# Early turn of head 0's row maxima, and one common beat order for all four phases

A Trainium2 kernel in raw Bass, reviewed for correctness before it was run.

## The reference

~~~python
import numpy as np
import jax
import jax.numpy as jnp
def _softmax(x, axis=-1):
    return jax.nn.softmax(x, axis=axis)
def _gelu(x):
    return jax.nn.gelu(x, approximate=True)
def _silu(x):
    return jax.nn.silu(x)
def _sigmoid(x):
    return jax.nn.sigmoid(x)
def _layernorm(x, axis=-1, eps=1e-05):
    m = jnp.mean(x, axis=axis, keepdims=True)
    v = jnp.var(x, axis=axis, keepdims=True)
    return (x - m) / jnp.sqrt(v + eps)
def _scatter_add(tgt, idx, src, axis=0):
    return tgt.at[idx].add(src)
def _segment_sum(src, seg, n):
    return jax.ops.segment_sum(src, seg, n)
kernel_name = 'mk_recurrent_d1_jaxref_r4_6f8e87'
def setup_inputs(seed: int=0):
    np.random.seed(seed)
    _w = jnp.asarray
    def _L0_attn_setup():
        import jax, jax.numpy as jnp
        import numpy as np
        B, N, H = (1, 1024, 512)
        NH, HD = (16, H // 16)
        WINDOW = 1024
        EPS = 1e-06
        THETA = 10000.0
        NEG = -1e+30
        def rmsnorm(x, w):
            var = jnp.mean(jnp.square(x.astype(jnp.float32)), axis=-1, keepdims=True)
            return (x * jax.lax.rsqrt(var + EPS)).astype(w.dtype) * w
        def rotate_half(x):
            x1, x2 = (x[..., :x.shape[-1] // 2], x[..., x.shape[-1] // 2:])
            return jnp.concatenate((-x2, x1), axis=-1)
        key = jax.random.key(seed)
        k1, k2, k3 = jax.random.split(key, 3)
        x = jax.random.normal(k1, (B, N, H), dtype=jnp.float32)
        w_qkv = jax.random.normal(k2, (H, 3 * H), dtype=jnp.float32) * (1.0 / np.sqrt(H))
        w_out = jax.random.normal(k3, (H, H), dtype=jnp.float32) * (1.0 / np.sqrt(H))
        q_gamma = jnp.ones((HD,), dtype=jnp.float32)
        k_gamma = jnp.ones((HD,), dtype=jnp.float32)
        return {'x': x, 'w_qkv': w_qkv, 'w_out': w_out, 'q_gamma': q_gamma, 'k_gamma': k_gamma}
    _L0_attn_in = _L0_attn_setup()
    def _L0_ffn_setup():
        import jax, jax.numpy as jnp
        import numpy as np
        DIM = 512
        HID = 1408
        ZERO_POINT = 128.0
        def _qlinear(x, wq, scale):
            W = (wq.astype(jnp.float32) - ZERO_POINT) * scale[:, None]
            return jnp.einsum('bsd,hd->bsh', x, W)
        key = jax.random.key(seed)
        ks = jax.random.split(key, 7)
        B, S = (4, 512)
        sg = jax.random.uniform(ks[1], (HID,)) * (0.02 / np.sqrt(DIM)) + 0.0001
        su = jax.random.uniform(ks[3], (HID,)) * (0.02 / np.sqrt(DIM)) + 0.0001
        sd = jax.random.uniform(ks[5], (DIM,)) * (0.02 / np.sqrt(HID)) + 0.0001
        return {'x': jax.random.normal(ks[0], (B, S, DIM), dtype=jnp.float32), 'wq_gate': jax.random.randint(ks[2], (HID, DIM), 0, 64, dtype=jnp.int32), 's_gate': sg, 'wq_up': jax.random.randint(ks[4], (HID, DIM), 0, 64, dtype=jnp.int32), 's_up': su, 'wq_down': jax.random.randint(ks[6], (DIM, HID), 0, 64, dtype=jnp.int32), 's_down': sd}
    _L0_ffn_in = _L0_ffn_setup()
    _d = {'L0_attn_x': _L0_attn_in['x'], 'L0_attn_w_qkv': _L0_attn_in['w_qkv'], 'L0_attn_w_out': _L0_attn_in['w_out'], 'L0_attn_q_gamma': _L0_attn_in['q_gamma'], 'L0_attn_k_gamma': _L0_attn_in['k_gamma'], 'L0_ffn_wq_gate': _L0_ffn_in['wq_gate'], 'L0_ffn_s_gate': _L0_ffn_in['s_gate'], 'L0_ffn_wq_up': _L0_ffn_in['wq_up'], 'L0_ffn_s_up': _L0_ffn_in['s_up'], 'L0_ffn_wq_down': _L0_ffn_in['wq_down'], 'L0_ffn_s_down': _L0_ffn_in['s_down']}
    _x0 = _d['L0_attn_x']
    _d['L0_attn_x'] = jax.random.normal(jax.random.fold_in(jax.random.key(seed), 1), (4, 512, 512), dtype=_x0.dtype)
    del _x0
    return _d
def reference(L0_attn_x, L0_attn_w_qkv, L0_attn_w_out, L0_attn_q_gamma, L0_attn_k_gamma, L0_ffn_wq_gate, L0_ffn_s_gate, L0_ffn_wq_up, L0_ffn_s_up, L0_ffn_wq_down, L0_ffn_s_down):
    def _L0_attn_ref(x, w_qkv, w_out, q_gamma, k_gamma):
        import jax, jax.numpy as jnp
        import numpy as np
        B, N, H = (1, 1024, 512)
        NH, HD = (16, H // 16)
        WINDOW = 1024
        EPS = 1e-06
        THETA = 10000.0
        NEG = -1e+30
        def rmsnorm(x, w):
            var = jnp.mean(jnp.square(x.astype(jnp.float32)), axis=-1, keepdims=True)
            return (x * jax.lax.rsqrt(var + EPS)).astype(w.dtype) * w
        def rotate_half(x):
            x1, x2 = (x[..., :x.shape[-1] // 2], x[..., x.shape[-1] // 2:])
            return jnp.concatenate((-x2, x1), axis=-1)
        b, n, _ = x.shape
        qkv = jnp.einsum('bnh,hm->bnm', x, w_qkv)
        q, k, v = jnp.split(qkv, 3, axis=-1)
        q = q.reshape(b, n, NH, HD).transpose(0, 2, 1, 3)
        k = k.reshape(b, n, NH, HD).transpose(0, 2, 1, 3)
        v = v.reshape(b, n, NH, HD).transpose(0, 2, 1, 3)
        q = rmsnorm(q, q_gamma)
        k = rmsnorm(k, k_gamma)
        inv_freq = 1.0 / THETA ** (jnp.arange(0, HD, 2, dtype=jnp.float32) / HD)
        t = jnp.arange(n, dtype=jnp.float32)
        freqs = t[:, None] * inv_freq[None, :]
        emb = jnp.concatenate((freqs, freqs), axis=-1)
        cos = jnp.cos(emb)[None, None, :, :]
        sin = jnp.sin(emb)[None, None, :, :]
        q = q * cos + rotate_half(q) * sin
        k = k * cos + rotate_half(k) * sin
        kv_len = k.shape[-2]
        q_idx = jnp.arange(n)[:, None] + (kv_len - n)
        k_idx = jnp.arange(kv_len)[None, :]
        mask = (q_idx >= k_idx) & (q_idx - k_idx <= WINDOW)
        scores = jnp.einsum('bhqd,bhkd->bhqk', q, k) / np.sqrt(HD)
        scores = jnp.where(mask[None, None, :, :], scores, NEG)
        attn = jax.nn.softmax(scores, axis=-1)
        out = jnp.einsum('bhqk,bhkd->bhqd', attn, v)
        out = out.transpose(0, 2, 1, 3).reshape(b, n, H)
        return jnp.einsum('bnh,hm->bnm', out, w_out)
    def _L0_ffn_ref(x, wq_gate, s_gate, wq_up, s_up, wq_down, s_down):
        import jax, jax.numpy as jnp
        import numpy as np
        DIM = 512
        HID = 1408
        ZERO_POINT = 128.0
        def _qlinear(x, wq, scale):
            W = (wq.astype(jnp.float32) - ZERO_POINT) * scale[:, None]
            return jnp.einsum('bsd,hd->bsh', x, W)
        gate = _qlinear(x, wq_gate, s_gate)
        gate = jax.nn.silu(gate)
        up = _qlinear(x, wq_up, s_up)
        return _qlinear(gate * up, wq_down, s_down)
    x = L0_attn_x
    xn = _layernorm(x, axis=-1)
    s = _L0_attn_ref(xn, L0_attn_w_qkv, L0_attn_w_out, L0_attn_q_gamma, L0_attn_k_gamma)
    g = _silu(_L0_ffn_ref(xn, L0_ffn_wq_gate, L0_ffn_s_gate, L0_ffn_wq_up, L0_ffn_s_up, L0_ffn_wq_down, L0_ffn_s_down))
    x = x + s * g
    return x
_drawn_inputs = setup_inputs
def setup_inputs(seed=0):
    import zlib
    import numpy as np
    out = dict(_drawn_inputs(seed))
    spreads = {'L0_attn_q_gamma': (1.0, 0.6), 'L0_attn_k_gamma': (1.0, 0.6)}
    factors = {'L0_attn_w_qkv': 8.0,
     'L0_attn_w_out': 8.0,
     'L0_ffn_s_gate': 8.0,
     'L0_ffn_s_up': 8.0,
     'L0_ffn_s_down': 8.0}
    for name, (base, spread) in spreads.items():
        noise = np.random.default_rng([zlib.crc32(name.encode()), seed]).standard_normal(out[name].shape)
        drawn = base * np.exp(spread * noise) if base else spread * noise
        out[name] = jnp.asarray(drawn.astype(out[name].dtype))
    for name, factor in factors.items():
        out[name] = (out[name] * factor).astype(out[name].dtype)
    return out
~~~

## The kernel before

This version passed the check below.

Parts that the change does not touch are left out, as marked.

~~~python
from contextlib import ExitStack
import numpy as np
import concourse.bass as bass
from concourse import mybir
ALU = mybir.AluOpType
ACT = mybir.ActivationFunctionType
AX = mybir.AxisListType
F32 = mybir.dt.float32
F32R = mybir.dt.float32r
BF16 = mybir.dt.bfloat16
I32 = mybir.dt.int32
B, N, H = 4, 512, 512
NH = 16
HD = H // NH
P = 128
TB = N // P
KT = H // P
G = 4
HG = NH // G
GC = HG * HD
HID = 1408
MT = HID // P
LN_EPS, RMS_EPS, THETA, NEG, ZERO = 1e-5, 1e-6, 10000.0, -1e30, 128.0
SCALE = 1.0 / float(np.sqrt(HD))
VW = 2 * HD + 1
KS = 3 * HD
VR = 4
ST_OPS = [[(0, 0, 512)], [(1, 0, 384), (3, 384, 128)], [(2, 0, 256)]]
SM_OPS = [[(0, 1, 2, 3)], [(0, 1), (2, 3)], [(0,), (1,), (2,), (3,)], [(0,), (1,), (2,), (3,)]]
SM_BASE = [sum(len(o) for o in SM_OPS[:t]) for t in range(TB)]
SM_UNIT = sum(len(o) for o in SM_OPS)
NOP = len(ST_OPS)
ST_W = [sum(o[2] for o in ops) for ops in ST_OPS]
ST_AT = [sum(ST_W[:e]) for e in range(NOP)]
UO = HG * NOP
def wait(eng, sem, value):
    if isinstance(value, int) and value <= 0:
        return
    eng.wait_ge(sem, value)
def wait_slot(eng, sem, n, pos, ring=2):
    value = n - pos if pos < ring - 1 else n - ring + 1
    if isinstance(value, int) and value <= 0:
        return
    eng.wait_ge(sem, value)
def build(nc, x, w_qkv, w_out, q_gamma, k_gamma, w_gate, s_gate, w_up, s_up, w_down, s_down,
          cos_tab, sin_tab, ident, ident_b, mask_s, mask_t, s_dram, rd_dram, xnt_dram, out):
    top = ExitStack()
    with top:
        def sem(name):
            return top.enter_context(nc.semaphore(name))
        def tiles(stack):
            def sb(name, shape, dt=F32):
                return stack.enter_context(nc.sbuf_tensor(name, shape, dt))
            return sb
        psum = [top.enter_context(nc.psum_tensor(f"bank{n}", [P, 512], F32)) for n in range(8)]
        QKV_PS, X_PS, W_PS, ST_PS, PV_PS = psum[0:2], psum[2:4], psum[4], psum[5:7], psum[7]
        GU_PS, DN_PS = psum[0:4], psum[4:8]
# ... lines 58 to 64 left out
        xnt_l = sb("xnt_l", [P, KT, N], F32R)
        idf = sb("idf", [P, P])
        idr = sb("idr", [P, P], F32R)
        idb = sb("idb", [P, P], BF16)
# ... lines 69 to 83 left out
        ra = sb("ra", [P, 2, 2, HG, HD])
        rb = sb("rb", [P, 2, 2, HG, HD])
        ctab, stab = rb[:, 0, 0], rb[:, 0, 1]
        qp = sb("qp", [P, 2, 2 * GC])
        tt = sb("tt", [P, 2, HG, 6, HD], F32R)
        qst = sb("qst", [P, 2, HG, N], F32R)
        kst = sb("kst", [P, 2, HG, N], F32R)
        va = sb("va", [P, VR, TB, HG, VW], F32R)
        mx = sb("mx", [P, HG * TB])
        mrow = sb("mrow", [HG * TB, P], F32R)
        den16 = sb("den16", [P, HG * TB])
        rd16 = sb("rd16", [P, HG * TB])
        with ExitStack() as early:
            stage = tiles(early)("stage", [P, KT, G * 3 * GC + H])
        pf = sb("pf", [P, sum(ST_W)])
        ph = sb("ph", [P, sum(ST_W)], F32R)
        pl = sb("pl", [P, sum(ST_W)], F32R)
        oraw = sb("oraw", [VW, HG, N])
        oh = sb("oh", [P, N])
# ... lines 103 to 130 left out
        x_in = [sem(f"x_in{t}") for t in range(TB)]
        ln_s, ln_a, ln_v, ln_r = sem("ln_s"), sem("ln_a"), sem("ln_v"), sem("ln_r")
        xn_ok, xt_full, xt_hi, xt_lo = sem("xn_ok"), sem("xt_full"), sem("xt_hi"), sem("xt_lo")
        xs_out = sem("xs_out")
        qkv_full, sq_ok, vh_ok, ss_ok, rr_ok = (sem(n) for n in ("qkv_full", "sq_ok", "vh_ok", "ss_ok", "rr_ok"))
        qn_ok, vl_ok, rope_ok, qp_ok = (sem(n) for n in ("qn_ok", "vl_ok", "rope_ok", "qp_ok"))
        th_ok, tl_ok, tq_full, tk_full = (sem(n) for n in ("th_ok", "tl_ok", "tq_full", "tk_full"))
        tq_ev, tk_ev = sem("tq_ev"), sem("tk_ev")
        sm_full, sm_ok, mt_full, mt_ok, m_in = (sem(n) for n in ("sm_full", "sm_ok", "mt_full", "mt_ok", "m_in"))
        st_full, p_ok, pl_ok, pv_ok, o_ev = (sem(n) for n in ("st_full", "p_ok", "pl_ok", "pv_ok", "o_ev"))
        og_in, d_in, rd_ok, rd_out, rb_in = (sem(n) for n in ("og_in", "d_in", "rd_ok", "rd_out", "rb_in"))
        os_ok, on_ok, onh_ok, onl_ok = (sem(n) for n in ("os_ok", "on_ok", "onh_ok", "onl_ok"))
        wo_full, s_ev = sem("wo_full"), sem("s_ev")
        s_out = [sem("s_out0"), sem("s_out1")]
        a_act, a_dve, a_pool = sem("a_act"), sem("a_dve"), sem("a_pool")
        ws_in = [sem("ws_in0"), sem("ws_in1")]
        wc_ok, wd_ok, c2_in = sem("wc_ok"), sem("wd_ok"), sem("c2_in")
        xb_in = [sem("xb_in0"), sem("xb_in1")]
        gu_full, gs_ok, hf_ok, hh_ok, hl_ok = (sem(n) for n in ("gu_full", "gs_ok", "hf_ok", "hh_ok", "hl_ok"))
# ... lines 150 to 153 left out
        def run_beats(eng, beat):
            for c in range(-8, 8):
                beat(0, c)
            with eng.Fori(0, B - 1) as r:
                for c in range(8, 24):
                    beat(r, c)
            for c in range(8, 25):
                beat(B - 1, c)
        def there(index, count):
            return not isinstance(index, int) or 0 <= index < count
        SM_A, SM_B, SM_C = [(0,), (0,), (0,), (0, 1)], [(), (1,), (1,), (2, 3)], [(), (), (2, 3), ()]
        NB = B * G * TB
        def at(c, first):
            d, t = divmod(c - first, 16)
            return (d, t) if t < TB else (0, None)
        def sm_count(r, c):
            return SM_UNIT * 4 * r + SM_UNIT * (c // 4) + SM_BASE[c % 4]
        @block.sync
        def _(sp):
            def load_x(b, t):
                sp.dma_start(xr[:, t, :], x[b, t * P:(t + 1) * P, :]
                             if isinstance(b, int) else
                             x[bass.ds(b, 1), t * P:(t + 1) * P, :].rearrange("o p d -> (o p) d")
                             ).then_inc(x_in[t], 16)
            load_x(0, 0)
            load_x(0, 1)
            sp.dma_start(idf[:], ident).then_inc(c_in, 16)
            sp.dma_start(stage[:, :, 0:3 * GC], w_qkv[:, :, 0:3 * GC]).then_inc(w_in[0], 16)
            load_x(0, 2)
# ... lines 183 to 204 left out
            def beat(r, c):
                if c == 8 and there(r + 1, B):
                    turned = sp.snap(4 * (r + 1))
                    wait(sp, xt_full, turned)
                    for t in range(TB):
                        load_x(r + 1, t)
                if there(16 * r + c - 1, NB):
                    i, h = 4 * r + (c - 1) // 4, (c - 1) % 4
                    gather(i, h)
                    if h == HG - 1:
                        den_out(i)
                        den_in(i)
                d, t = at(c, 9)
                if t == TB - 1 and there(r + 1 + d, B):
                    nb = r + 1 + d
                    wait(sp, xt_hi, 4 * nb + 4)
                    wait(sp, xt_lo, 4 * nb + 4)
                    for n, t_ in ((0, xnt_h), (1, xnt_l)):
                        dst = xnt_dram[n, nb] if isinstance(nb, int) else \
                            xnt_dram[n, bass.ds(nb, 1)].rearrange("o p k n -> (o p) k n")
                        sp.dma_start(dst, t_[:].bitcast(F32)).then_inc(xs_out, 16)
# ... lines 226 to 232 left out
            sp.wait_ge(xs_out, 32 * B)
            def load_xb(b, par):
                for n, t in ((0, xb_h), (1, xb_l)):
                    src = xnt_dram[n, b] if isinstance(b, int) else \
                        xnt_dram[n, bass.ds(b, 1)].rearrange("o p k n -> (o p) k n")
                    sp.dma_start(t[:, par].bitcast(F32), src).then_inc(xb_in[par], 16)
            load_xb(0, 0)
            for m in range(MT):
# ... lines 241 to 282 left out
        def _(pool):
            pool.memset(kst[KS:KS + 1, :, :, :].bitcast(F32), 1.0).then_inc(ones_ok, 1)
            pool.wait_ge(ones_ok, 1)
            pool.memset(half[:], -0.5).then_inc(ones_ok, 1)
# ... lines 287 to 289 left out
            for a in range(2):
                for t in range(TB):
                    pool.tensor_tensor(cg[:, t, a, :], ctab[:, t, :], gam[:, a, :], ALU.mult).then_inc(tab_ok, 1)
                    for lo, hi in ((0, HD // 2), (HD // 2, 0)):
                        pool.tensor_tensor(sg[:, t, a, lo:lo + HD // 2], stab[:, t, lo:lo + HD // 2],
                                           gam[:, a, hi:hi + HD // 2], ALU.mult).then_inc(tab_ok, 1)
            pool.wait_ge(tab_ok, 2 * TB * 3)
            def rstd_block(b, t):
# ... lines 298 to 319 left out
            def norm(i):
                wait(pool, os_ok, i + 1)
                wait(pool, rb_in, 16 * (i + 1))
                pool.tensor_tensor(oh[:], oh[:], rdb[:], ALU.mult).then_inc(on_ok, 1)
            def beat(r, c):
                j, k = 16 * r + c, c % 4
# ... lines 326 to 339 left out
        def _(act):
# ... lines 341 to 344 left out
            def split_w(g):
                act.wait_ge(w_in[g], 16)
                if g < G:
                    cols = slice(g * 3 * GC, (g + 1) * 3 * GC)
                    act.activation(wq_h[:, :, cols], stage[:, :, cols], ACT.Copy).then_inc(w_hi, 1)
                else:
                    act.activation(wo_h[:], stage[:, :, G * 3 * GC:], ACT.Copy).then_inc(w_hi, 1)
            def xt_high(b, t):
                n = 4 * b + t
# ... lines 354 to 357 left out
                act.activation(xnt_h[:, :, t * P:(t + 1) * P], W_PS[:].rearrange("p (k n) -> p k n", k=KT),
                               ACT.Copy).then_inc(xt_hi, 1)
            def square(n, s, v, t):
                wait(act, qkv_full, n + 1)
# ... lines 362 to 365 left out
                act.activation(va[:, v, t, :, 0:HD],
                               QKV_PS[s][:, 2 * GC:3 * GC].rearrange("p (h d) -> p h d", d=HD),
                               ACT.Copy).then_inc(vh_ok, 1)
            def t_high(n, s):
                wait(act, qp_ok, n + 1)
                wait(act, tk_full, n - 1)
                v = qp[:, s, :].rearrange("p (a h d) -> p h a d", a=2, h=HG)
                act.activation(tt[:, s, :, 0:4:3, :], v, ACT.Copy)
                act.activation(tt[:, s, :, 1:6:4, :], v, ACT.Copy).then_inc(th_ok, 1)
            def q_evac(n, par, t):
                if t == 0:
                    wait(act, st_full, NOP * (n - 5) + 1)
                wait(act, tq_full, n + 1)
                act.activation(qst[0:KS, par, :, t * P:(t + 1) * P],
                               W_PS[0:KS, :].rearrange("p (h n) -> p h n", h=HG), ACT.Copy).then_inc(tq_ev, 1)
            def k_evac(n, par, t):
                wait(act, tk_full, n + 1)
                act.activation(kst[0:KS, par, :, t * P:(t + 1) * P],
                               W_PS[0:KS, :].rearrange("p (h n) -> p h n", h=HG), ACT.Copy).then_inc(tk_ev, 1)
            def exps(j, c, e):
                w, tile = ST_W[e], slice(ST_AT[e], ST_AT[e] + ST_W[e])
                bank = ST_PS[(NOP * c + e) % 2]
                n = NOP * j + e
                wait(act, st_full, n + 1)
                wait(act, pv_ok, n - NOP + 1)
                act.activation(pf[:, tile], bank[:, 0:w], ACT.Exp, scale=SCALE)
                act.activation(ph[:, tile], bank[:, 0:w], ACT.Exp, scale=SCALE).then_inc(p_ok, 1)
            def o_evac(j, i, h):
                wait(act, pv_ok, NOP * (j + 1))
                if h == 0:
                    wait(act, og_in, 16 * 2 * HG * i)
                    wait(act, d_in, 16 * i)
                act.activation(oraw[:, h, :], PV_PS[0:VW, :], ACT.Copy).then_inc(o_ev, 1)
            def o_high(i, g):
                wait(act, on_ok, i + 1)
                if g == 0:
                    wait(act, wo_full, i)
                act.activation(on_h[:, g, :], oh[:], ACT.Copy).then_inc(onh_ok, 1)
            def m_evac(i, par):
                wait(act, mt_full, i + 1)
                wait(act, m_in, 16 * i)
                act.activation(mrow[:], ST_PS[0][0:HG * TB, 0:P], ACT.Copy, scale=-1.0).then_inc(mt_ok, 1)
                wait(act, mt_ok, i + 1)
                act.dma_start(qst[KS:KS + 1, par, :, :].bitcast(F32).rearrange(
                    "o h (t n) -> o (h t) n", t=TB), mrow[:].bitcast(F32)).then_inc(m_in, 16)
            def s_evac(b, t):
                n = 4 * b + t
                wait(act, wo_full, n + 1)
                wait(act, s_out[t % 2], 16 * (2 * b + t // 2 + 1))
                act.activation(s_sb[:, t % 2, :], W_PS[:], ACT.Copy).then_inc(s_ev, 1)
                wait(act, s_ev, n + 1)
                dst = s_dram[b, t * P:(t + 1) * P, :] if isinstance(b, int) else \
                    s_dram[bass.ds(b, 1), t * P:(t + 1) * P, :].rearrange("o p d -> (o p) d")
                act.dma_start(dst, s_sb[:, t % 2, :]).then_inc(s_out[t % 2], 16)
            def beat(r, c):
                j, k = 16 * r + c, c % 4
                attend, turned = there(j, NB), there(j + 5, NB)
                if c == 0 and isinstance(r, int) and r == 0:
                    act.wait_ge(w_lo, G + 1)
                def scores_out():
                    d, t = at(c, 20)
                    if t is not None and there(r + d, B):
                        s_evac(r + d, t)
                def q_out():
                    if turned:
                        q_evac(j + 5, (c + 5) // 4 % 2, (c + 5) % 4)
                def o_out():
                    if there(j - 1, NB):
                        o_evac(j - 1, 4 * r + (c - 1) // 4, (c - 1) % 4)
                def xn_out():
                    d, t = at(c, 9)
                    if t is not None and there(r + 1 + d, B):
                        xt_high(r + 1 + d, t)
                if turned:
                    t_high(j + 5, (c + 5) % 2)
                if k == 0:
                    xn_out()
                    o_out()
                    scores_out()
                    q_out()
                if attend:
                    exps(j, c, 0)
                if k:
                    xn_out()
                if k == 3 and there(4 * r + (c - 7) // 4, B * G):
                    o_high(4 * r + (c - 7) // 4, (c - 7) // 4 % 4)
                if attend:
                    exps(j, c, 1)
                if k:
                    scores_out()
                    q_out()
                    o_out()
                if attend:
                    exps(j, c, 2)
                if k == 3 and there(j + 4, NB):
                    m_evac(4 * r + (c + 4) // 4, (c + 4) // 4 % 2)
                if turned:
                    k_evac(j + 5, (c + 5) // 4 % 2, (c + 5) % 4)
                if there(j + 7, NB):
                    square(j + 7, (c + 7) % 2, (c + 7) // 4 % VR, (c + 7) % 4)
                if isinstance(r, int) and r == 0 and -6 <= c <= -3:
# ... lines 467 to 473 left out
            def gate(b, m):
# ... lines 475 to 477 left out
                act.activation(gs[:, GP(m), :], GU_PS[2 * GP(m)][:], ACT.Silu,
                               scale=sgu[:, 0, m:m + 1]).then_inc(gs_ok, 1)
            def high(b, m):
                n = MT * b + m
                wait(act, hf_ok, n + 1)
                if m == 0:
                    wait(act, dn_full, 4 * b)
                act.activation(ht_h[:, m, :], hf[:, GP(m), :], ACT.Copy).then_inc(hh_ok, 1)
            def outer(b, t):
                n = 4 * b + t
# ... lines 488 to 505 left out
        def _(dve):
            dve.wait_ge(c_in, 16 * 8)
            dve.tensor_copy(idr[:], idf[:]).then_inc(idr_ok, 1)
            def split_w(g):
                dve.wait_ge(w_hi, g + 1)
                if g < G:
                    cols = slice(g * 3 * GC, (g + 1) * 3 * GC)
                    dve.tensor_tensor(wq_l[:, :, cols], stage[:, :, cols], wq_h[:, :, cols].bitcast(F32),
                                      ALU.subtract).then_inc(w_lo, 1)
                else:
                    dve.tensor_tensor(wo_l[:], stage[:, :, G * 3 * GC:], wo_h[:].bitcast(F32),
                                      ALU.subtract).then_inc(w_lo, 1)
            def ln_stats(b, t):
# ... lines 519 to 525 left out
                wait(dve, ln_a, n + 1)
                dve.tensor_scalar(ve[:, s, 0:1], mv[:, s, 1:2], LN_EPS, None, ALU.add).then_inc(ln_v, 1)
            def ln_apply(b, t):
                n = 4 * b + t
                s = t % 2
                wait(dve, ln_r, n + 1)
                dve.tensor_scalar(xr[:, t, :], xr[:, t, :], mv[:, s, 0:1], rstd[:, s, 0:1],
                                  ALU.subtract, ALU.mult).then_inc(xn_ok, 1)
            def xt_low(b, t):
                n = 4 * b + t
                wait(dve, xt_hi, n + 1)
# ... lines 537 to 543 left out
            def unit_rms(n, s, v, t):
# ... lines 545 to 547 left out
                dve.tensor_tensor(qn[:, s].rearrange("p a h d -> p (a h) d"),
                                  QKV_PS[s][:, 0:2 * GC].rearrange("p (h d) -> p h d", d=HD),
                                  rr[:, s, :].rearrange("p (h o) -> p h o", o=1).to_broadcast([P, 2 * HG, HD]),
                                  ALU.mult).then_inc(qn_ok, 1)
                dve.tensor_tensor(va[:, v, t, :, HD:2 * HD],
                                  QKV_PS[s][:, 2 * GC:3 * GC].rearrange("p (h d) -> p h d", d=HD),
# ... lines 554 to 560 left out
            def t_low(n, s):
                wait(dve, th_ok, n + 1)
                dve.tensor_tensor(tt[:, s, :, 2:5:2, :], qp[:, s, :].rearrange("p (a h d) -> p h a d", a=2, h=HG),
                                  tt[:, s, :, 0:4:3, :].bitcast(F32), ALU.subtract).then_inc(tl_ok, 1)
            def p_low(j, e):
                tile = slice(ST_AT[e], ST_AT[e] + ST_W[e])
                wait(dve, p_ok, NOP * j + e + 1)
                dve.tensor_tensor(pl[:, tile], pf[:, tile], ph[:, tile].bitcast(F32),
                                  ALU.subtract).then_inc(pl_ok, 1)
            def maxima(r, c, ops):
                qb, w = c % 4, (c % 4 + 1) * P
                for o in ops:
                    if o >= len(SM_OPS[qb]):
                        continue
                    heads = SM_OPS[qb][o]
                    if qb == 0 and o == 0:
                        wait(dve, mt_full, 4 * r + c // 4)
                    wait(dve, sm_full, sm_count(r, c) + o + 1)
                    h0 = heads[0]
                    dve.tensor_reduce(mx[:].rearrange("p (h t) -> p h t", t=TB)[:, h0:h0 + len(heads), qb],
                                      X_PS[(sm_count(0, c) + o) % 2][:, 0:len(heads) * w].rearrange(
                                          "p (h n) -> p h n", n=w), AX.X, ALU.max).then_inc(sm_ok, 1)
            def recip(i):
                wait(dve, d_in, 16 * (i + 1))
                wait(dve, rd_out, 16 * i)
                dve.reciprocal(rd16[:], den16[:]).then_inc(rd_ok, 1)
            def o_low(i, g):
                wait(dve, onh_ok, i + 1)
                dve.tensor_tensor(on_l[:, g, :], oh[:], on_h[:, g, :].bitcast(F32),
                                  ALU.subtract).then_inc(onl_ok, 1)
            def beat(r, c):
                j, k = 16 * r + c, c % 4
                attend, mxs, rms = there(j, NB), there(j + 4, NB), there(j + 6, NB)
                if rms:
                    squares(j + 6, (c + 6) % 2)
                d_x, t_x = at(c, 9)
                xn_on = t_x is not None and there(r + 1 + d_x, B)
                d, t = at(c, 8)
                if k == 0 and xn_on:
                    xt_low(r + 1 + d_x, t_x)
                if there(j + 5, NB):
                    t_low(j + 5, (c + 5) % 2)
                if mxs:
                    maxima(r, c + 4, SM_A[k])
                if attend and k:
                    p_low(j, 0)
                if k and xn_on:
                    xt_low(r + 1 + d_x, t_x)
                if rms:
                    unit_rms(j + 6, (c + 6) % 2, (c + 6) // 4 % VR, (c + 6) % 4)
                if mxs:
                    maxima(r, c + 4, SM_B[k])
                if attend and k == 0:
                    p_low(j, 0)
                if t is not None and there(r + 1 + d, B):
                    ln_stats(r + 1 + d, t)
                if attend:
                    p_low(j, 1)
                if k == 1 and there(4 * r + (c - 5) // 4, B * G):
                    recip(4 * r + (c - 5) // 4)
                if k == 3 and there(4 * r + (c - 7) // 4, B * G):
                    o_low(4 * r + (c - 7) // 4, (c - 7) // 4 % 4)
                if mxs:
                    maxima(r, c + 4, SM_C[k])
                if rms:
                    rope_sum(j + 6, (c + 6) % 2)
                if attend:
                    p_low(j, 2)
                if t is not None and there(r + 1 + d, B):
                    ln_apply(r + 1 + d, t)
                if isinstance(r, int) and r == 0 and -6 <= c <= -3:
# ... lines 632 to 639 left out
            for m in range(MT):
                dve.wait_ge(ws_in[m % 2], 16 * (m // 2 + 1))
                dve.tensor_scalar(wgu[:, m], wst[:, m % 2, :].rearrange("p (k n) -> p k n", k=KT), -ZERO, None,
                                  ALU.add).then_inc(wc_ok, 1)
            def down_weights():
                for q in range(MT):
                    n = MT + q
                    dve.wait_ge(ws_in[n % 2], 16 * (n // 2 + 1))
                    dve.tensor_scalar(wd[:, q, :], wst[:, n % 2, 0:H], -ZERO, None, ALU.add).then_inc(wc_ok, 1)
            def hidden(b, m, s):
                n = MT * b + m
# ... lines 651 to 653 left out
                dve.scalar_tensor_tensor(hf[:, s, :], GU_PS[2 * s + 1][:], sgu[:, 1, m:m + 1], gs[:, s, :],
                                         ALU.mult, ALU.mult).then_inc(hf_ok, 1)
            def low(b, m, s):
                n = MT * b + m
# ... lines 658 to 660 left out
            def scaled(b, t):
                n = 4 * b + t
                wait(dve, dn_full, n + 1)
                wait_slot(dve, g_ok, n, t)
                dve.tensor_tensor(yt[:, t % 2, :], DN_PS[t][:], sdb[:], ALU.mult).then_inc(y_ok, 1)
            def finish(b, t):
                n = 4 * b + t
# ... lines 668 to 670 left out
                wait(dve, r_out[s], 16 * (2 * b + t // 2))
                dve.tensor_tensor(res[:, s, :], gt[:, s, :], xs[:, s, 1, :], ALU.mult).then_inc(sgx_ok, 1)
                wait(dve, sgx_ok, n + 1)
                dve.tensor_tensor(res[:, s, :], res[:, s, :], xs[:, s, 0, :], ALU.add).then_inc(res_ok, 1)
# ... lines 675 to 691 left out
        def _(pe):
# ... lines 693 to 695 left out
            def xn_turn(n_, b, t):
# ... lines 697 to 700 left out
                for k in range(KT):
                    op = pe.transpose(W_PS[:, k * P:(k + 1) * P], xr[:, t, k * P:(k + 1) * P], idf[:])
                op.then_inc(xt_full, 1)
            def project(r, c, half_):
                n, g, t, s = 16 * r + c, c // 4 % 4, c % 4, c % 2
                if half_ == 0:
# ... lines 707 to 716 left out
                todo = [(x_, w_, k) for x_, w_ in ((xnt_h, wq_h), (xnt_l, wq_h), (xnt_h, wq_l)) for k in range(KT)]
                m = len(todo) // 2
                for a, (x_, w_, k) in list(enumerate(todo))[half_ * m:half_ * m + m]:
                    op = pe.matmul(QKV_PS[s][:, 0:3 * GC], x_[:, k, t * P:(t + 1) * P], w_[:, k, cols],
                                   start=(a == 0), stop=(a == len(todo) - 1))
                if half_:
                    op.then_inc(qkv_full, 1)
            def turn(r, c, a):
                n, s = 16 * r + c, c % 2
                wait(pe, tl_ok, n + 1)
                wait(pe, tq_ev if a else tk_ev, n + a)
                for h in range(HG):
                    op = pe.transpose(W_PS[0:KS, h * P:(h + 1) * P].bitcast(F32R),
                                      tt[:, s, h, 3 * a:3 * a + 3, :].rearrange("p c d -> p (c d)"), idr[:])
                op.then_inc((tq_full, tk_full)[a], 1)
            def scores_t(r, c, e):
                n, par, h = NOP * (16 * r + c) + e, c // 4 % 2, c % 4
                if h == 0 and e == 0:
                    wait(pe, m_in, 16 * (4 * r + c // 4 + 1))
                wait(pe, p_ok, n - 1)
                bank = ST_PS[(NOP * c + e) % 2]
                for j, c0, w in ST_OPS[e]:
                    pe.matmul(bank[:, c0:c0 + w], kst[0:KS + 1, par, h, j * P:(j + 1) * P],
                              qst[0:KS + 1, par, h, j * P:N], start=True, stop=False)
                    op = pe.matmul(bank[:, c0:c0 + P], idb[:], msk_t[:], start=False, stop=True)
                op.then_inc(st_full, 1)
            def p_v(r, c, e):
                j_, v, h = 16 * r + c, c // 4 % VR, c % 4
                wait(pe, pl_ok, NOP * j_ + e + 1)
# ... lines 746 to 749 left out
                for j, c0, w in ST_OPS[e]:
                    a = ST_AT[e] + c0
                    for part in (ph, pl):
                        op = pe.matmul(PV_PS[0:VW, j * P:N], va[:, v, j, h, :], part[:, a:a + w],
                                       start=(j == 0 and part is ph), stop=(j == 2 and part is pl))
                op.then_inc(pv_ok, 1)
            def maxima(r, c, ops):
                n, par, qb, w = 16 * r + c, c // 4 % 2, c % 4, (c % 4 + 1) * P
                for o in ops:
                    if o >= len(SM_OPS[qb]):
                        continue
                    if o == 0:
                        wait(pe, tq_ev, n + 1)
                        wait(pe, tk_ev, n + 1)
                    wait(pe, sm_ok, sm_count(r, c) + o - 1)
                    bank = X_PS[(sm_count(0, c) + o) % 2]
                    for a, h in enumerate(SM_OPS[qb][o]):
                        pe.matmul(bank[:, a * w:(a + 1) * w], qst[0:KS, par, h, qb * P:(qb + 1) * P],
                                  kst[0:KS, par, h, 0:w], start=True, stop=False)
                        op = pe.matmul(bank[:, (a + 1) * w - P:(a + 1) * w], idb[:], msk_s[:], start=False, stop=True)
                    op.then_inc(sm_full, 1)
            def max_turn(r, c):
                wait(pe, sm_ok, sm_count(r, c + 1))
                wait(pe, p_ok, NOP * (16 * r + c - 4) + 2)
                pe.transpose(ST_PS[0][0:HG * TB, 0:P], mx[:], idf[:]).then_inc(mt_full, 1)
            def out_proj(b, t, part):
                if t == 0 and part == 0:
                    wait(pe, onl_ok, 4 * b + 4)
                todo = [(o_, w_, g) for o_, w_ in ((on_h, wo_h), (on_l, wo_h), (on_h, wo_l)) for g in range(G)]
                m = len(todo) // 3
                for a, (o_, w_, g) in list(enumerate(todo))[part * m:part * m + m]:
                    op = pe.matmul(W_PS[:], o_[:, g, t * P:(t + 1) * P], w_[:, g, :],
                                   start=(a == 0), stop=(a == len(todo) - 1))
                if part == 2:
                    op.then_inc(wo_full, 1)
            def beat(r, c):
                j, k = 16 * r + c, c % 4
                attend, mxs, proj = there(j, NB), there(j + 4, NB), there(j + 7, NB)
                turned, before = there(j + 5, NB), there(j - 1, NB)
                d_o, t_o = at(c, 20)
                d_x, t_x = at(c, 9)
                def turn_q():
                    if turned:
                        if t_o is not None and there(r + d_o, B):
                            wait(pe, s_ev, 4 * (r + d_o) + t_o + 1)
                        if t_x is not None and there(r + 1 + d_x, B):
                            wait(pe, xt_lo, 4 * (r + 1 + d_x) + t_x + 1)
                        turn(r, c + 5, 0)
                def turn_k():
                    if turned:
                        turn(r, c + 5, 1)
                def w_bank(part):
                    if t_o is not None and there(r + d_o, B):
                        out_proj(r + d_o, t_o, part)
                    if part == 1 and t_x is not None and there(r + 1 + d_x, B):
                        xn_turn(j + 4, r + 1 + d_x, t_x)
                if k:
                    if attend:
                        scores_t(r, c, 0)
                    if mxs:
                        maxima(r, c + 4, SM_A[k])
                    w_bank(1)
                    if attend:
                        scores_t(r, c, 1)
                    if before:
                        p_v(r, c - 1, 1)
                    w_bank(2)
                    if proj and t_x is None:
                        project(r, c + 7, 0)
                    turn_q()
                    if proj and t_x is not None:
                        project(r, c + 7, 0)
                    if mxs:
                        maxima(r, c + 4, SM_B[k])
                    if before:
                        p_v(r, c - 1, 2)
                    if attend:
                        scores_t(r, c, 2)
                    if proj:
                        project(r, c + 7, 1)
                    turn_k()
                    if mxs:
                        maxima(r, c + 4, SM_C[k])
                    if k == 3 and mxs:
                        max_turn(r, c + 4)
                else:
                    if before:
                        p_v(r, c - 1, 1)
                    w_bank(1)
                    if proj and t_x is None:
                        project(r, c + 7, 0)
                    if before:
                        p_v(r, c - 1, 2)
                    if mxs:
                        maxima(r, c + 4, SM_A[k])
                    w_bank(2)
                    if proj and t_x is not None:
                        project(r, c + 7, 0)
                    turn_q()
                    if attend:
                        scores_t(r, c, 0)
                        scores_t(r, c, 1)
                    if proj:
                        project(r, c + 7, 1)
                    turn_k()
                    if attend:
                        scores_t(r, c, 2)
                if attend:
                    p_v(r, c, 0)
                d, t = at(c, 19)
                if t is not None and there(r + d, B):
                    wait(pe, tk_ev, min(j + 6, NB) if isinstance(j, int) else j + 6)
                    if not turned:
                        wait(pe, s_ev, 4 * (r + d) + t)
                    out_proj(r + d, t, 0)
            run_beats(pe, beat)
            pe.wait_ge(s_ev, 4 * B)
            def gate_up(b, par, m, s):
                n = MT * b + m
                wait(pe, wc_ok, m + 1)
                wait_slot(pe, hf_ok, n, m)
                for a in range(2):
                    todo = [(x_, k) for x_ in (xb_h, xb_l) for k in range(KT)]
                    for j, (x_, k) in enumerate(todo):
                        op = pe.matmul(GU_PS[2 * s + a][:], wgu[:, m, k, a * P:(a + 1) * P], x_[:, par, k, :],
                                       start=(j == 0), stop=(j == len(todo) - 1))
                op.then_inc(gu_full, 1)
            def down(b, t):
# ... lines 878 to 881 left out
                for m in range(MT):
                    if t == 0:
                        wait(pe, hl_ok, MT * b + m + 1)
                    for h_ in (ht_h, ht_l):
                        op = pe.matmul(DN_PS[t][:], h_[:, m, t * P:(t + 1) * P], wd[:, m, :],
                                       start=(m == 0 and h_ is ht_h), stop=(m == MT - 1 and h_ is ht_l))
                op.then_inc(dn_full, 1)
            with pe.Fori(0, B // 2) as bb:
# ... lines 890 to 896 left out
def kernel(L0_attn_x, L0_attn_w_qkv, L0_attn_w_out, L0_attn_q_gamma, L0_attn_k_gamma,
# ... lines 898 to 903 left out
    inv = (1.0 / np.float32(THETA) ** (np.arange(0, HD, 2, dtype=np.float32) / np.float32(HD))).astype(np.float32)
    ang = np.arange(N, dtype=np.float32)[:, None] * inv[None, :]
    ang = np.concatenate([ang, ang], -1)
    sign = np.where(np.arange(HD) < HD // 2, -1.0, 1.0)
# ... lines 908 to 932 left out
    d = {k: nc.dram_tensor(k, a.shape, mybir.dt.from_np(a.dtype), kind="ExternalInput").ap()
         for k, a in arrays.items()}
    s_dram = nc.dram_tensor("s_dram", (B, N, H), F32, kind="Internal").ap()
    rd_dram = nc.dram_tensor("rd_dram", (1, HG * N), F32, kind="Internal").ap()
    xnt_dram = nc.dram_tensor("xnt_dram", (2, B, P, KT, N), F32, kind="Internal").ap()
    out = nc.dram_tensor("out", (B, N, H), F32, kind="ExternalOutput").ap()
# ... lines 939 to 944 left out
~~~

## The change

The change lets the first head of each group start its scores before the maxima of all four heads have been turned. A `TURN` step in the last query block transposes head 0's maxima through an `X_PS` bank, DVE negates them into `mrow0`, and a separate DMA guarded by `m0_in` puts them in the bias row of `qst`. The other twelve rows keep the old route through `max_turn`, `m_evac` and `m_in`. With head 0's wait shortened, the special ordering for `k == 0` on PE, ACT and DVE is dropped and every beat runs the same sequence.

~~~diff
--- before.py
+++ after.py
@@ -25,9 +25,10 @@
 VW = 2 * HD + 1
 KS = 3 * HD
 VR = 4
 ST_OPS = [[(0, 0, 512)], [(1, 0, 384), (3, 384, 128)], [(2, 0, 256)]]
-SM_OPS = [[(0, 1, 2, 3)], [(0, 1), (2, 3)], [(0,), (1,), (2,), (3,)], [(0,), (1,), (2,), (3,)]]
+TURN = ()
+SM_OPS = [[(0, 1, 2, 3)], [(0, 1), (2, 3)], [(0,), (1,), (2,), (3,)], [(0,), (1,), (2,), TURN, (3,)]]
 SM_BASE = [sum(len(o) for o in SM_OPS[:t]) for t in range(TB)]
 SM_UNIT = sum(len(o) for o in SM_OPS)
 NOP = len(ST_OPS)
 ST_W = [sum(o[2] for o in ops) for ops in ST_OPS]
@@ -89,9 +90,10 @@
         qst = sb("qst", [P, 2, HG, N], F32R)
         kst = sb("kst", [P, 2, HG, N], F32R)
         va = sb("va", [P, VR, TB, HG, VW], F32R)
         mx = sb("mx", [P, HG * TB])
-        mrow = sb("mrow", [HG * TB, P], F32R)
+        mrow0 = sb("mrow0", [TB, P], F32R)
+        mrow = sb("mrow", [(HG - 1) * TB, P], F32R)
         den16 = sb("den16", [P, HG * TB])
         rd16 = sb("rd16", [P, HG * TB])
         with ExitStack() as early:
             stage = tiles(early)("stage", [P, KT, G * 3 * GC + H])
@@ -136,8 +138,9 @@
         qn_ok, vl_ok, rope_ok, qp_ok = (sem(n) for n in ("qn_ok", "vl_ok", "rope_ok", "qp_ok"))
         th_ok, tl_ok, tq_full, tk_full = (sem(n) for n in ("th_ok", "tl_ok", "tq_full", "tk_full"))
         tq_ev, tk_ev = sem("tq_ev"), sem("tk_ev")
         sm_full, sm_ok, mt_full, mt_ok, m_in = (sem(n) for n in ("sm_full", "sm_ok", "mt_full", "mt_ok", "m_in"))
+        m0_in = sem("m0_in")
         st_full, p_ok, pl_ok, pv_ok, o_ev = (sem(n) for n in ("st_full", "p_ok", "pl_ok", "pv_ok", "o_ev"))
         og_in, d_in, rd_ok, rd_out, rb_in = (sem(n) for n in ("og_in", "d_in", "rd_ok", "rd_out", "rb_in"))
         os_ok, on_ok, onh_ok, onl_ok = (sem(n) for n in ("os_ok", "on_ok", "onh_ok", "onl_ok"))
         wo_full, s_ev = sem("wo_full"), sem("s_ev")
@@ -160,9 +163,9 @@
             for c in range(8, 25):
                 beat(B - 1, c)
         def there(index, count):
             return not isinstance(index, int) or 0 <= index < count
-        SM_A, SM_B, SM_C = [(0,), (0,), (0,), (0, 1)], [(), (1,), (1,), (2, 3)], [(), (), (2, 3), ()]
+        SM_A, SM_B, SM_C = [(0,), (0,), (0,), (0, 1)], [(), (1,), (1,), (2, 3)], [(), (), (2, 3), (4,)]
         NB = B * G * TB
         def at(c, first):
             d, t = divmod(c - first, 16)
             return (d, t) if t < TB else (0, None)
@@ -403,12 +406,16 @@
                 act.activation(on_h[:, g, :], oh[:], ACT.Copy).then_inc(onh_ok, 1)
             def m_evac(i, par):
                 wait(act, mt_full, i + 1)
                 wait(act, m_in, 16 * i)
-                act.activation(mrow[:], ST_PS[0][0:HG * TB, 0:P], ACT.Copy, scale=-1.0).then_inc(mt_ok, 1)
+                act.activation(mrow[:], ST_PS[0][0:(HG - 1) * TB, 0:P], ACT.Copy, scale=-1.0).then_inc(mt_ok, 1)
                 wait(act, mt_ok, i + 1)
-                act.dma_start(qst[KS:KS + 1, par, :, :].bitcast(F32).rearrange(
+                act.dma_start(qst[KS:KS + 1, par, 1:HG, :].bitcast(F32).rearrange(
                     "o h (t n) -> o (h t) n", t=TB), mrow[:].bitcast(F32)).then_inc(m_in, 16)
+            def m0_out(r, c, par):
+                wait(act, sm_ok, sm_count(r, c) + 4)
+                act.dma_start(qst[KS:KS + 1, par, 0:1, :].bitcast(F32).rearrange(
+                    "o h (t n) -> o (h t) n", t=TB), mrow0[:].bitcast(F32)).then_inc(m0_in, 16)
             def s_evac(b, t):
                 n = 4 * b + t
                 wait(act, wo_full, n + 1)
                 wait(act, s_out[t % 2], 16 * (2 * b + t // 2 + 1))
@@ -437,25 +444,20 @@
                     if t is not None and there(r + 1 + d, B):
                         xt_high(r + 1 + d, t)
                 if turned:
                     t_high(j + 5, (c + 5) % 2)
-                if k == 0:
-                    xn_out()
-                    o_out()
-                    scores_out()
-                    q_out()
                 if attend:
                     exps(j, c, 0)
-                if k:
-                    xn_out()
+                xn_out()
+                if attend:
+                    exps(j, c, 1)
+                scores_out()
                 if k == 3 and there(4 * r + (c - 7) // 4, B * G):
                     o_high(4 * r + (c - 7) // 4, (c - 7) // 4 % 4)
-                if attend:
-                    exps(j, c, 1)
-                if k:
-                    scores_out()
-                    q_out()
-                    o_out()
+                q_out()
+                o_out()
+                if k == 3 and there(j + 4, NB):
+                    m0_out(r, c + 4, (c + 4) // 4 % 2)
                 if attend:
                     exps(j, c, 2)
                 if k == 3 and there(j + 4, NB):
                     m_evac(4 * r + (c + 4) // 4, (c + 4) // 4 % 2)
@@ -575,11 +577,16 @@
                     heads = SM_OPS[qb][o]
                     if qb == 0 and o == 0:
                         wait(dve, mt_full, 4 * r + c // 4)
                     wait(dve, sm_full, sm_count(r, c) + o + 1)
+                    bank = X_PS[(sm_count(0, c) + o) % 2]
+                    if heads == TURN:
+                        wait(dve, m0_in, 16 * (4 * r + c // 4))
+                        dve.tensor_scalar(mrow0[:], bank[0:TB, 0:P], -1.0, None, ALU.mult).then_inc(sm_ok, 1)
+                        continue
                     h0 = heads[0]
                     dve.tensor_reduce(mx[:].rearrange("p (h t) -> p h t", t=TB)[:, h0:h0 + len(heads), qb],
-                                      X_PS[(sm_count(0, c) + o) % 2][:, 0:len(heads) * w].rearrange(
+                                      bank[:, 0:len(heads) * w].rearrange(
                                           "p (h n) -> p h n", n=w), AX.X, ALU.max).then_inc(sm_ok, 1)
             def recip(i):
                 wait(dve, d_in, 16 * (i + 1))
                 wait(dve, rd_out, 16 * i)
@@ -592,27 +599,22 @@
                 j, k = 16 * r + c, c % 4
                 attend, mxs, rms = there(j, NB), there(j + 4, NB), there(j + 6, NB)
                 if rms:
                     squares(j + 6, (c + 6) % 2)
-                d_x, t_x = at(c, 9)
-                xn_on = t_x is not None and there(r + 1 + d_x, B)
-                d, t = at(c, 8)
-                if k == 0 and xn_on:
-                    xt_low(r + 1 + d_x, t_x)
                 if there(j + 5, NB):
                     t_low(j + 5, (c + 5) % 2)
                 if mxs:
                     maxima(r, c + 4, SM_A[k])
-                if attend and k:
+                if attend:
                     p_low(j, 0)
-                if k and xn_on:
-                    xt_low(r + 1 + d_x, t_x)
+                d, t = at(c, 9)
+                if t is not None and there(r + 1 + d, B):
+                    xt_low(r + 1 + d, t)
                 if rms:
                     unit_rms(j + 6, (c + 6) % 2, (c + 6) // 4 % VR, (c + 6) % 4)
                 if mxs:
                     maxima(r, c + 4, SM_B[k])
-                if attend and k == 0:
-                    p_low(j, 0)
+                d, t = at(c, 8)
                 if t is not None and there(r + 1 + d, B):
                     ln_stats(r + 1 + d, t)
                 if attend:
                     p_low(j, 1)
@@ -730,10 +732,10 @@
                                       tt[:, s, h, 3 * a:3 * a + 3, :].rearrange("p c d -> p (c d)"), idr[:])
                 op.then_inc((tq_full, tk_full)[a], 1)
             def scores_t(r, c, e):
                 n, par, h = NOP * (16 * r + c) + e, c // 4 % 2, c % 4
-                if h == 0 and e == 0:
-                    wait(pe, m_in, 16 * (4 * r + c // 4 + 1))
+                if h < 2 and e == 0:
+                    wait(pe, m_in if h else m0_in, 16 * (4 * r + c // 4 + 1))
                 wait(pe, p_ok, n - 1)
                 bank = ST_PS[(NOP * c + e) % 2]
                 for j, c0, w in ST_OPS[e]:
                     pe.matmul(bank[:, c0:c0 + w], kst[0:KS + 1, par, h, j * P:(j + 1) * P],
@@ -762,17 +764,21 @@
                         wait(pe, tq_ev, n + 1)
                         wait(pe, tk_ev, n + 1)
                     wait(pe, sm_ok, sm_count(r, c) + o - 1)
                     bank = X_PS[(sm_count(0, c) + o) % 2]
+                    if SM_OPS[qb][o] == TURN:
+                        wait(pe, sm_ok, sm_count(r, c) + 1)
+                        pe.transpose(bank[0:TB, 0:P], mx[:, 0:TB], idf[:]).then_inc(sm_full, 1)
+                        continue
                     for a, h in enumerate(SM_OPS[qb][o]):
                         pe.matmul(bank[:, a * w:(a + 1) * w], qst[0:KS, par, h, qb * P:(qb + 1) * P],
                                   kst[0:KS, par, h, 0:w], start=True, stop=False)
                         op = pe.matmul(bank[:, (a + 1) * w - P:(a + 1) * w], idb[:], msk_s[:], start=False, stop=True)
                     op.then_inc(sm_full, 1)
             def max_turn(r, c):
                 wait(pe, sm_ok, sm_count(r, c + 1))
                 wait(pe, p_ok, NOP * (16 * r + c - 4) + 2)
-                pe.transpose(ST_PS[0][0:HG * TB, 0:P], mx[:], idf[:]).then_inc(mt_full, 1)
+                pe.transpose(ST_PS[0][0:(HG - 1) * TB, 0:P], mx[:, TB:], idf[:]).then_inc(mt_full, 1)
             def out_proj(b, t, part):
                 if t == 0 and part == 0:
                     wait(pe, onl_ok, 4 * b + 4)
                 todo = [(o_, w_, g) for o_, w_ in ((on_h, wo_h), (on_l, wo_h), (on_h, wo_l)) for g in range(G)]
@@ -802,59 +808,36 @@
                     if t_o is not None and there(r + d_o, B):
                         out_proj(r + d_o, t_o, part)
                     if part == 1 and t_x is not None and there(r + 1 + d_x, B):
                         xn_turn(j + 4, r + 1 + d_x, t_x)
-                if k:
-                    if attend:
-                        scores_t(r, c, 0)
-                    if mxs:
-                        maxima(r, c + 4, SM_A[k])
-                    w_bank(1)
-                    if attend:
-                        scores_t(r, c, 1)
-                    if before:
-                        p_v(r, c - 1, 1)
-                    w_bank(2)
-                    if proj and t_x is None:
-                        project(r, c + 7, 0)
-                    turn_q()
-                    if proj and t_x is not None:
-                        project(r, c + 7, 0)
-                    if mxs:
-                        maxima(r, c + 4, SM_B[k])
-                    if before:
-                        p_v(r, c - 1, 2)
-                    if attend:
-                        scores_t(r, c, 2)
-                    if proj:
-                        project(r, c + 7, 1)
-                    turn_k()
-                    if mxs:
-                        maxima(r, c + 4, SM_C[k])
-                    if k == 3 and mxs:
-                        max_turn(r, c + 4)
-                else:
-                    if before:
-                        p_v(r, c - 1, 1)
-                    w_bank(1)
-                    if proj and t_x is None:
-                        project(r, c + 7, 0)
-                    if before:
-                        p_v(r, c - 1, 2)
-                    if mxs:
-                        maxima(r, c + 4, SM_A[k])
-                    w_bank(2)
-                    if proj and t_x is not None:
-                        project(r, c + 7, 0)
-                    turn_q()
-                    if attend:
-                        scores_t(r, c, 0)
-                        scores_t(r, c, 1)
-                    if proj:
-                        project(r, c + 7, 1)
-                    turn_k()
-                    if attend:
-                        scores_t(r, c, 2)
+                if attend:
+                    scores_t(r, c, 0)
+                if mxs:
+                    maxima(r, c + 4, SM_A[k])
+                w_bank(1)
+                if attend:
+                    scores_t(r, c, 1)
+                if before:
+                    p_v(r, c - 1, 1)
+                w_bank(2)
+                if proj and t_x is None:
+                    project(r, c + 7, 0)
+                turn_q()
+                if proj and t_x is not None:
+                    project(r, c + 7, 0)
+                if mxs:
+                    maxima(r, c + 4, SM_B[k])
+                if before:
+                    p_v(r, c - 1, 2)
+                if attend:
+                    scores_t(r, c, 2)
+                if proj:
+                    project(r, c + 7, 1)
+                turn_k()
+                if mxs:
+                    maxima(r, c + 4, SM_C[k])
+                if k == 3 and mxs:
+                    max_turn(r, c + 4)
                 if attend:
                     p_v(r, c, 0)
                 d, t = at(c, 19)
                 if t is not None and there(r + d, B):
~~~

## The check

The check is the build for the chip, then a run in the instruction-level simulator with its race detector on. The run must end, and the outputs must be finite and agree with the reference within bounds. The ways it can end:

A. it passes
B. a data race: two accesses to the same memory (SBUF, PSUM or DRAM) that nothing orders, a PSUM bank conflict among them
C. a semaphore race: a wait that different increments can meet, or an increment or clear that is not ordered with a wait and can change what the wait sees
D. deadlock or hang: instructions wait on each other for ever, whether the build finds the cycle, the simulator stops, or the run times out
E. NaN or inf turns up in an output or on the way
F. wrong values: finite, but they differ from the reference by more than the check allows
G. a read of memory that was never written or still holds another tile's data, or an access out of bounds
H. the build refuses the kernel: no space, an operand or instruction that the hardware rules do not allow, or a check of the builder such as low-precision accumulation
I. the chip stops the program with an error

## The review, before the run

**`ST_PS[0]`, the place to trust least.** `max_turn` writes the twelve remaining rows there with `pe.transpose(ST_PS[0][0:(HG - 1) * TB, 0:P], ...)`. ACT reads them in `m_evac`. The next writer is `scores_t` of the following beat: there `c % 4 == 0`, so `(NOP * c + 0) % 2 == 0`, which is the same bank.

Before the change, that `scores_t` (`h == 0`, `e == 0`) waited for `m_in` at `16 * (i + 1)`. That DMA is issued after `wait(act, mt_ok, i + 1)`, so the wait also proved that ACT had read the bank.

Now the line is `wait(pe, m_in if h else m0_in, ...)`, and head 0 waits only for `m0_in`. ACT issues the `m0_in` DMA in `m0_out`, ahead of `exps(j, c, 2)` and `m_evac`, so it says nothing about the read.

The other wait is `wait(pe, p_ok, n - 1)`, with n = 3j' for the new beat j'. The value 3j' − 1 = 3(j' − 1) + 2 covers `exps` 0 and 1 of the previous beat. Both precede `m_evac` on ACT.

First trip, with numbers:
- At c = −1, PE runs `max_turn(0, 3)`. `attend` is false, so no `p_v` follows. `at(-1, 19)` gives no tile, so no `out_proj` follows either.
- At c = 0, the first PE work is now `scores_t(0, 0, 0)`. It waits for `m0_in >= 16`, and its `p_ok` value of −1 is skipped.
- It then writes `ST_PS[0][:, 0:512]`, over the 12 × 128 words `m_evac(0)` must read. No semaphore runs from that read to this write. `mt_ok` is waited on only by ACT, and PE reaches `m_in` only at h = 1.

In later groups `p_v(r, c, 0)` sits between, but its `pl_ok` comes from `exps` 0. Its omitted waits would concern V and the PV bank, where `o_evac` also precedes `m_evac`. Only c = 19 (or 3) is covered by chance, through `wait(pe, tk_ev, ...)`, because `k_evac` follows `m_evac`. The 2 µs DMA may hide the order in time, but it does not create one. The PSUM page of the Trainium skill asks for a semaphore guard per bank and quadrant; this pair shares quadrant 0.

**`X_PS` ring.** `SM_UNIT` becomes 1+2+4+5 = 12 and `SM_BASE` is 0, 1, 3, 7. A batch is 48 steps, so bank parity holds across `Fori`. Each step n waits for `sm_ok >= n - 1`, including `TURN`. Safe.

**`mx`.** `TURN` reads columns 0:4 after `sm_count + 1`, when head 0's last block is reduced. `max_turn` reads 4:16 after all 12 steps. DVE overwrites `mx` only after `mt_full`, and has itself waited for `TURN`'s `sm_full`. Safe.

**`mrow0` and `m0_in`.** DVE waits for `16 * i` before rewriting `mrow0`, so one DMA is in flight at a time. ACT waits for `sm_count + 4`, which is exactly the `TURN` step. Safe.

**Bias row of `qst`.** Heads 0 and 1:4 are disjoint bytes. The readers of group i − 2 precede `TURN` in PE order, and `sm_full` then `sm_ok` carry that to ACT. Safe.

**Hang.** In a `k == 3` beat, PE reaches `TURN` after `turn_q`. `m0_out` needs DVE's SM_B, which needs SM_A, `exps` 0 and earlier beats. `o_evac` needs `p_v(c-1, 2)`, whose `pl_ok` is from the beat before. `o_high` now follows `scores_out`, which awaits the same `wo_full`. No cycle found.

**Shapes and build.** The views are [1,4,128] from [4,128] and [1,12,128] from [12,128], the old form split. DVE has one PSUM input. `mrow0` adds 512 bytes per partition and there is one more semaphore; space cannot be totalled from the shown lines.

**Numerics.** The negated maximum still goes to float32r and cancels in the softmax. No new unwritten read is visible.

Chances: A 7%, B 85%, C 1%, D 2%, E 0.5%, F 2%, G 0.5%, H 1.5%, I 0.5%.

Forecast: B

## The result

The version failed with a data race.

~~~text
PsumBankConflict: PSUM bank conflict (core 0): PE WRITE(bank5) and the earlier Activation READ(bank5) both use PSUM bank 5, partitions 0-31, and nothing orders them: the earlier instruction is Activation instruction #49 and engine PE is only synchronized with Activation instructions through #47. Two engines may not access one 2048-byte PSUM bank within the same 32-partition quadrant at the same time, reads included and whether or not their bytes overlap (here partitions 0-11 on Activation and 0-127 on PE): the bank is one single-ported RAM per partition and the hardware does not arbitrate. On trn2 the NEFF runs to completion and NRT reports TRAINIUM_NC_ERROR_TYPE_PSUM_COLLISION (NRT_EXEC_COMPLETED_WITH_ERR, code 1004), a colliding read can return corrupted data and a colliding Activation or DVE write is mostly dropped; measured for every pairing of a PE write, an Activation read or write and a DVE read or write in one block, clean across quadrants and across banks. Order the two with a semaphore wait, or put them on different banks. (neuron-cc's scheduler fences such pairs, in a pass concourse does not run; Tile serializes the accesses to each PSUM bank.)
Prior Instruction I-1104 : ACT Activation wait:S[mt_full]>=1 out=[dt.float32r@mrow_set:[[128, 12], [1, 128]]] in=[dt.float32@bank5_set:[[512, 12], [1, 128]], 0, -1, 0] func=ActivationFunctionType.Copy  update:S[mt_ok]++1
Current Instruction I-4529 :  PE Matmult wait:S[m0_in]>=16 out=[dt.float32@bank5_set:[[512, 128], [1, 512]]] in=[dt.float32r@qst_set:[[4096, 97], [1, 512]], dt.float32r@kst_set:[[4096, 97], [1, 128]]] start_tensor_calc=True stop_tensor_calc=False tile_size=(128, 128) tile_position=(0, 0) 
~~~

## The repair

A later version passed the same check. Against the failing version:

~~~diff
--- before.py
+++ after.py
@@ -729,18 +729,20 @@
                 wait(pe, tq_ev if a else tk_ev, n + a)
                 for h in range(HG):
                     op = pe.transpose(W_PS[0:KS, h * P:(h + 1) * P].bitcast(F32R),
                                       tt[:, s, h, 3 * a:3 * a + 3, :].rearrange("p c d -> p (c d)"), idr[:])
                 op.then_inc((tq_full, tk_full)[a], 1)
             def scores_t(r, c, e):
                 n, par, h = NOP * (16 * r + c) + e, c // 4 % 2, c % 4
                 if h < 2 and e == 0:
                     wait(pe, m_in if h else m0_in, 16 * (4 * r + c // 4 + 1))
+                if h == 0 and e == 0:
+                    wait(pe, mt_ok, 4 * r + c // 4 + 1)
                 wait(pe, p_ok, n - 1)
                 bank = ST_PS[(NOP * c + e) % 2]
                 for j, c0, w in ST_OPS[e]:
                     pe.matmul(bank[:, c0:c0 + w], kst[0:KS + 1, par, h, j * P:(j + 1) * P],
                               qst[0:KS + 1, par, h, j * P:N], start=True, stop=False)
                     op = pe.matmul(bank[:, c0:c0 + P], idb[:], msk_t[:], start=False, stop=True)
                 op.then_inc(st_full, 1)
             def p_v(r, c, e):
                 j_, v, h = 16 * r + c, c // 4 % VR, c % 4
~~~

## Why

The fault lies in who may write `ST_PS[0]` (psum[5], the tool's bank5) after the row maxima have been turned through it.

**Two accesses.** `max_turn` transposes the twelve remaining rows into the bank. ACT reads them in `m_evac` with `act.activation(mrow[:], ST_PS[0][0:(HG - 1) * TB, 0:P], ...)`. The next writer is `scores_t` with h = 0, e = 0, because `(NOP * c + 0) % 2` is 0 whenever `c % 4` is 0.

**What ordered them before.** The old `scores_t` waited for `m_in` at `16 * (4 * r + c // 4 + 1)`. ACT issues that DMA only after `wait(act, mt_ok, i + 1)`, and `mt_ok` rises when the read completes. So `m_in` proved two things: the bias row was written, and the bank was free.

The change makes head 0 wait for `m0_in`. Its DMA is issued in `m0_out`, which stands before `exps(j, c, 2)` and `m_evac` on ACT. It proves the first fact for head 0 and nothing about the read.

**The reported trip.**
- The ACT instruction waits for `mt_full>=1` and has twelve rows, so it is `m_evac(0)`, in beat c = -1.
- The PE instruction waits for `m0_in>=16`, so 4r + c//4 = 0. Its output is 512 columns, which is e = 0. It is `scores_t(0, 0, 0)`.
- Its other wait, `wait(pe, p_ok, n - 1)`, has the value -1 and is skipped.
- In the new common order `scores_t` opens the beat, so no other PE wait comes between.

Hence the tool finds PE synchronized with ACT only through #47, while the read is #49. The message does not say which instruction #47 is. The bytes overlap as well: partitions 0-11, columns 0-127.

**The reordering also took away a cover.** In the old k == 0 order, `turn_q` came before `scores_t`. At c = 0 its `turn` waits for `tk_ev` at 5, which `k_evac(4)` supplies. ACT runs that evacuation after `m_evac(0)` in beat c = -1. So the old order held a second proof wherever `turned` is true. In the last group (j = 60, j + 5 = 65) it is false. That the old order with only the new `m0_in` wait would pass the earlier groups is an inference, not run.

**The repair.** It adds two lines:

`if h == 0 and e == 0:`
`wait(pe, mt_ok, 4 * r + c // 4 + 1)`

`m_evac` raises `mt_ok` once per group, so the value i + 1 means that group i's read has completed. The wait is placed at the first writer of the bank after the turn and holds for every group. It is a cure, not a silencing: it restores the proof that `m_in` used to carry, without making head 0 wait for the `mrow` DMA.

It adds no cycle. `m_evac(i)` needs `max_turn` and `exps` 2 of the beat before, and PE has issued their sources earlier. The run passes. No line of the repair is unrelated.

**Not settled.** Only the first conflict is reported. Later groups have the same gap by the lines printed, apart from those where another wait covers it, as the `tk_ev` wait in beat c = 19 does. No run lists them. Nor is it shown how close in time the two accesses come.

## On a chip

By the PSUM page of the Trainium skill, harm is possible: a PE write and an ACT read in one bank and quadrant at once raise `PSUM_COLLISION`, the run ends with status 1004, and the read can return wrong data, here the maxima of heads 1 to 3 that `m_evac` negates. The code allows the overlap because nothing orders the two accesses, but no run shows whether they meet in time on a chip.

## The review in hindsight

The review named the exact pair, bank and trip. The deciding step was to ask what the old wait had carried besides the bias row: "the wait also proved that ACT had read the bank". It then checked the new wait against ACT's program order: "ACT issues the `m0_in` DMA in `m0_out`, ahead of `exps(j, c, 2)` and `m_evac`". Counting `p_ok` at -1 on the first trip closed the last way out.

There are two small flaws. "Only c = 19 (or 3) is covered by chance" is wrong about 3. Beat c = 3 is run only with r = 0, where `at(3, 19)` gives d = -1, so `there(-1, B)` is false and the `tk_ev` wait is not emitted.

The review noted that `scores_t` is now the first PE work of the beat, but named only the changed semaphore as the lost proof. It did not note that the old k == 0 order put `turn_q`, with its `tk_ev` wait, ahead of `scores_t`. Moving `scores_t` to the front of the beat removed that second proof.

## What to carry to other kernels

When a wait is replaced by an earlier or narrower one, list everything the old wait proved, including that a shared PSUM bank had been read, and find a wait that still proves each item. Follow the new semaphore back to where its DMA or instruction stands in the issuing engine's order; it says nothing about later instructions there. When work is also reordered, check whether an unrelated wait had been giving the same proof by standing earlier. Check PSUM by bank and quadrant at the next access from another engine, reads included, and look there for a wait that follows from the completion of the earlier access, such as the semaphore that access itself raises.
